# A change to a kernel

A Trainium2 kernel in raw Bass. Each change is traced through the code before it is run; then its result is given, and at the end why.

## The inputs

From the reference program:

~~~python
kernel_name = 'mk_xattn_seq_d1_seqx_r8_9db978'
~~~

The reference program's inputs, by name, type and shape:

~~~text
x: float32 [8, 56, 256]
ctx_2048: float32 [8, 1500, 256]
L0_xattn_ln1_scale: float32 [256]
L0_xattn_ln1_offset: float32 [256]
L0_xattn_wq1: float32 [256, 2048]
L0_xattn_bq1: float32 [2048]
L0_xattn_wk1: float32 [256, 2048]
L0_xattn_bk1: float32 [2048]
L0_xattn_wv1: float32 [256, 2048]
L0_xattn_bv1: float32 [2048]
L0_xattn_wo1: float32 [2048, 256]
L0_xattn_bo1: float32 [256]
L0_xattn_bias_k1: float32 [1, 1, 16, 128]
L0_xattn_bias_v1: float32 [1, 1, 16, 128]
L0_xattn_ln2_scale: float32 [256]
L0_xattn_ln2_offset: float32 [256]
L0_xattn_wq2: float32 [256, 2048]
L0_xattn_bq2: float32 [2048]
L0_xattn_wk2: float32 [256, 2048]
L0_xattn_bk2: float32 [2048]
L0_xattn_wv2: float32 [256, 2048]
L0_xattn_bv2: float32 [2048]
L0_xattn_wo2: float32 [2048, 256]
L0_xattn_bo2: float32 [256]
L0_xattn_bias_k2: float32 [1, 1, 16, 128]
L0_xattn_bias_v2: float32 [1, 1, 16, 128]
L0_xattn_ln_mlp_scale: float32 [256]
L0_xattn_ln_mlp_offset: float32 [256]
L0_xattn_w_fc1: float32 [256, 1024]
L0_xattn_b_fc1: float32 [1024]
L0_xattn_w_fc2: float32 [1024, 256]
L0_xattn_b_fc2: float32 [256]
~~~

## The kernel

This version passes the check below. Parts that the changes do not touch are left out, as marked.

~~~python
import concourse.bass as bass
from concourse import mybir
from contextlib import ExitStack
F32 = mybir.dt.float32
F32R = mybir.dt.float32r
ALU = mybir.AluOpType
ACT = mybir.ActivationFunctionType
X = mybir.AxisListType.X
ds = bass.ds
LAYERS, B, Q, D, H, K, T, F = 2, 8, 56, 256, 16, 128, 1500, 1024
P = 128
DC = D // P
ROWS = B * Q
RG = 4
RGP = ROWS // RG
FLAT = Q * H
TILES = FLAT // P
TQ = P // H
NT = B * TILES
CT = 125
NCT = T // CT
GRP = 4
NG = NCT // GRP
PIECES = 4
PCT = NCT // PIECES
PT_COLS = T // PIECES
BANK = 512
SPANS = [(0, BANK), (BANK, 2 * BANK), (2 * BANK, T)]
FT = F // P
QUADS = H // 4
JOBS = 2 * H
SCALE = float(K) ** -0.5
LN_EPS = 1e-5
HI, LO = 0, 1
TERMS = ((HI, HI), (HI, LO), (LO, HI))
COL_LN = 0
COL_BQ = COL_LN + 3 * 2 * DC
COL_BV = COL_BQ + LAYERS * H
COL_B1 = COL_BV + LAYERS * H
N_COLS = COL_B1 + FT
INIT = 4
LN_CHAIN = 4
EXTRA = 80
SPREAD = (TQ - 1) * H
def build(nc, x_rows, ctx_nat, ctx_tr, weights, cols, out_bias, head_rows, value_rows,
          ident_in, mask_in, pick_in, spread_in, dk_rows, out):
    stack = ExitStack()
    with stack:
# ... lines 49 to 56 left out
        def sem(name):
            return stack.enter_context(nc.semaphore(name))
# ... lines 59 to 66 left out
        col = sb("col", [P, N_COLS], F32)
        bo = sb("bo", [RGP, 3, D], F32)
        lb = sb("lb", [P, NT], F32)
# ... lines 70 to 76 left out
        g_cols = sb("g_cols", [P, DC, H], F32)
# ... lines 78 to 102 left out
        qs = sb("qs", [P, 2, DC, P], F32R)
# ... lines 104 to 108 left out
        N_TR, N_NAT = DC * 2 * T, NCT * 2 * D
# ... lines 110 to 116 left out
        ht32 = sb("ht32", [P, DC, ROWS], F32)
        ht = sb("ht", [P, 2, DC, ROWS], F32R)
# ... lines 119 to 137 left out
        logits = stack.enter_context(nc.psum_tensor("logits", [P, 3 * BANK], F32))
        single = [stack.enter_context(nc.psum_tensor(f"bank{i}", [P, BANK], F32)) for i in range(3, 8)]
        bank = [logits[:, i * BANK:(i + 1) * BANK] for i in range(3)] + [t[:, :] for t in single]
        TP = [bank[3], bank[4], bank[7]]
        O_BANK, OT_BANK = bank[5], bank[6]
        LN_BANK = [bank[6], bank[7]]
        Q_BANK = [bank[3], bank[4], bank[2], bank[7]]
        QP_BANK = [[bank[5], bank[6]], [bank[0], bank[1]]]
        C_BANK = [bank[3], bank[4], bank[6], bank[7]]
        Y_BANK = [bank[0], bank[1], bank[2], bank[5]]
# ... lines 148 to 151 left out
        cq_step, cq_ready, dv_ready = sem("cq_step"), sem("cq_ready"), sem("dv_ready")
        nat_in, tr_in = sem("nat_in"), sem("tr_in")
        nat_hi, nat_lo, tr_hi, tr_lo = sem("nat_hi"), sem("nat_lo"), sem("tr_hi"), sem("tr_lo")
        w_in = [sem(f"w_in{u}") for u in range(4)]
        w_hi, w_lo, w_used = sem("w_hi"), sem("w_lo"), sem("w_used")
        hrow_in, dk_ready, dk_written, dk_in = sem("hrow_in"), sem("dk_ready"), sem("dk_written"), sem("dk_in")
        gp_ready, gp_used = sem("gp_ready"), sem("gp_used")
        ln_stats, ln_aggr, ln_chain, ln_pow = sem("ln_stats"), sem("ln_aggr"), sem("ln_chain"), sem("ln_pow")
        xn_ready, xt_mm = sem("xn_ready"), sem("xt_mm")
        h32_ready, h_hi, h_lo = sem("h32_ready"), sem("h_hi"), sem("h_lo")
        q_mm, q_hi, q_lo = sem("q_mm"), sem("q_hi"), sem("q_lo")
        qp_mm, qp_out0, qp_out1 = sem("qp_mm"), sem("qp_out0"), sem("qp_out1")
        lb_mm, lb_rows_ready, lb_spread, lb_ready = (
            sem("lb_mm"), sem("lb_rows_ready"), sem("lb_spread"), sem("lb_ready"))
        qs_hi, qs_lo = sem("qs_hi"), sem("qs_lo")
        s_mm = sem("s_mm")
        mx_step, max_ready = sem("mx_step"), sem("max_ready")
        exp_done, pe_done = sem("exp_done"), sem("pe_done")
        den_ready, rden_ready, pn_ready = sem("den_ready"), sem("rden_ready"), sem("pn_ready")
        tp_mm, pt_hi, pt_lo = sem("tp_mm"), sem("pt_hi"), sem("pt_lo")
        pv_mm, onlo_ready, on_ready = sem("pv_mm"), sem("onlo_ready"), sem("on_ready")
        ot_mm, ot_out = sem("ot_mm"), sem("ot_out")
        pn_picked = sem("pn_picked")
        dv80_step, p80_hi, p80_lo = sem("dv80_step"), sem("p80_hi"), sem("p80_lo")
        pm_ready, oth_hi, oth_lo = sem("pm_ready"), sem("oth_hi"), sem("oth_lo")
        c_mm, c_hi, c_lo, g32_ready = sem("c_mm"), sem("c_hi"), sem("c_lo"), sem("g32_ready")
        y_mm, xb_ready, x_ready = sem("y_mm"), sem("xb_ready"), sem("x_ready")
        out_written = sem("out_written")
        settled = sem("settled")
        N_CONSTS = 9
        def settle(eng):
            eng.sem_inc(settled, 1)
        started_by = {
            "pe": [w_used, xt_mm, q_mm, qp_mm, lb_mm, lb_spread, s_mm, tp_mm, pv_mm, ot_mm, pn_picked, c_mm, y_mm],
            "act": [w_hi, h_hi, q_hi, qp_out0, exp_done, pe_done, pt_hi, onlo_ready, ot_out, p80_hi, oth_hi, c_hi,
                    g32_ready],
            "dve": [x_ready, ln_stats, ln_aggr, ln_chain, xn_ready, h32_ready, h_lo, dk_ready, cq_step, cq_ready,
                    dv_ready, gp_ready, gp_used, q_lo, qp_out1, lb_rows_ready, nat_hi, tr_hi, lb_ready, mx_step, max_ready,
                    den_ready, rden_ready, pn_ready, pt_lo, on_ready, p80_lo, oth_lo, c_lo, xb_ready],
            "pool": [zeroed, setup_step, nat_lo, tr_lo, w_lo, ln_pow, qs_hi, qs_lo, dv80_step, pm_ready],
        }
        def start(eng, name):
            for counter in started_by[name]:
                eng.sem_inc(counter, INIT)
        qt_flat = qt[:].rearrange("p c b f -> p c (b f)")
        def head_rows_of(h):
            return qt[:].rearrange("p c b (q h) -> p c (b q) h", h=H)[:, :, :, ds(h, 1)].rearrange(
                "p c r a -> p c (r a)")
        def ctx_tr_part(slot, half, part, lo, hi):
            at = (half * 2 + part) * T
            return ctx[:, ds(slot, 1), at + lo:at + hi].rearrange("p a t -> p (a t)")
        def ctx_nat_tile(slot, t, width):
            at = N_TR + t * 2 * D
            return ctx[0:CT, ds(slot, 1), at:at + width].rearrange("p a t -> p (a t)")
        def as_f32(ap):
            return ap.bitcast(F32)
        def piece_views(slot, p):
            nat = ctx[0:CT, ds(slot, 1), ds(p * (PCT * 2 * D) + N_TR, PCT * 2 * D)].rearrange(
                "p a (t c d) -> p (a t) c d", t=PCT, c=2)
            tr = ctx[:, ds(slot, 1), 0:N_TR].rearrange("p a (c h t) -> p (a c) h t", c=DC, h=2)
            return nat, tr[:, :, :, ds(p * PT_COLS, PT_COLS)]
# ... lines 213 to 222 left out
            def load_nat(batch, n, p):
                sp.wait_ge(nat_lo, INIT + n)
                settle(sp)
                sp.dma_start(nat_stage[:], ctx_nat[ds(batch, 1), ds(p, 1)].rearrange(
                    "a b t c d -> (a b t) c d")).then_inc(nat_in, 16)
            def load_tr(batch, n, p):
                sp.wait_ge(tr_lo, INIT + n)
                settle(sp)
                sp.dma_start(tr_stage[:], ctx_tr[ds(batch, 1), ds(p, 1)].rearrange(
                    "a b p c t -> (a b p) c t")).then_inc(tr_in, 16)
# ... lines 233 to 283 left out
        def _(pool):
            def weight_lo(job, u):
                pool.wait_ge(w_hi, INIT + job + 1)
                settle(pool)
                nc.gpsimd.tensor_tensor(w[u][:, LO, :], w_raw[u][:], as_f32(w[u][:, HI, :]),
                                        ALU.subtract).then_inc(w_lo, 1)
            def nat_part_lo(slot, n, p):
                nat, _ = piece_views(slot, p)
                pool.wait_ge(nat_hi, INIT + n + 1)
                settle(pool)
                nc.gpsimd.tensor_tensor(nat[:, :, LO, :], nat_stage[:], as_f32(nat[:, :, HI, :]),
                                        ALU.subtract).then_inc(nat_lo, 1)
            def tr_part_lo(slot, n, p):
                _, tr = piece_views(slot, p)
                pool.wait_ge(tr_hi, INIT + n + 1)
                settle(pool)
                nc.gpsimd.tensor_tensor(tr[:, :, LO, :], tr_stage[:], as_f32(tr[:, :, HI, :]),
                                        ALU.subtract).then_inc(tr_lo, 1)
            def split_q(tile, n):
                src = qt_flat[:, :, ds(tile * P, P)]
                nc.gpsimd.tensor_copy(qs[:, HI], src).then_inc(qs_hi, 1)
                pool.wait_ge(qs_hi, INIT + n + 1)
                settle(pool)
                nc.gpsimd.tensor_tensor(qs[:, LO], src, as_f32(qs[:, HI]), ALU.subtract).then_inc(qs_lo, 1)
            def norm(m):
                pool.wait_ge(ln_chain, INIT + m * LN_CHAIN + 1)
                settle(pool)
                nc.gpsimd.tensor_tensor(ln_y[:], ln_v[:], minus_half[:], ALU.pow).then_inc(ln_pow, 1)
# ... lines 312 to 319 left out
            with pool.Fori(0, LAYERS) as l:
# ... lines 321 to 324 left out
                            nat_part_lo(0, l * (B * PIECES) + quad, quad)
                    tr_part_lo(0, l * (B * PIECES) + quad, quad)
                for u in range(2):
                    weight_lo(l * JOBS + (H + u), u)
                nat_part_lo(0, l * (B * PIECES) + PIECES - 1, PIECES - 1)
                tr_part_lo(0, l * (B * PIECES) + PIECES - 1, PIECES - 1)
                pool.wait_ge(qp_out0, INIT + (l + 1) * H)
                pool.wait_ge(qp_out1, INIT + (l + 1) * H)
                settle(pool)
                split_q(0, l * NT)
                pool.wait_ge(s_mm, INIT + (l * NT + 1) * 3)
                settle(pool)
                split_q(1, l * NT + 1)
                def next_q(b, r):
                    n = l * NT + b * TILES + (r + 2)
                    pool.wait_ge(s_mm, INIT + n * 3)
                    settle(pool)
                    split_q(b * TILES + (r + 2), n)
                next_q(0, 0)
                with pool.Fori(0, B - 1) as b:
                    for r in range(1, TILES + 1):
                        next_q(b, r)
                        if r <= PIECES:
                            piece = ((b + 1) & 1, l * (B * PIECES) + b * PIECES + PIECES + r - 1, r - 1)
                            nat_part_lo(*piece)
                            tr_part_lo(*piece)
                for r in range(1, TILES - 2):
                    next_q(B - 1, r)
                pool.wait_ge(pv_mm, INIT + (l + 1) * NT)
                settle(pool)
                pool.wait_ge(dv_ready, INIT + 1)
                dv_l = dv[:, ds(l, 1), :].rearrange("p a k -> p (a k)")
                nc.gpsimd.tensor_copy(dv80[:], dv_l).then_inc(dv80_step, 1)
                pool.wait_ge(dv80_step, INIT + l * 2 + 1)
                settle(pool)
                nc.gpsimd.tensor_tensor(dv80[32:64], dv_l[32:64], as_f32(dv80[32:64]),
                                        ALU.subtract).then_inc(dv80_step, 1)
                pool.wait_ge(dv80_step, INIT + l * 2 + 2)
                def mask_extra(h, s, free):
# ... lines 364 to 380 left out
            for u in range(4):
                weight_lo(LAYERS * JOBS + 4 + u, u)
        @block.tensor
        def _(pe):
            mm = nc.tensor.matmul
            def norm_transposes(m):
                pe.wait_ge(xn_ready, INIT + m * RG + RG)
                settle(pe)
                for c in range(DC):
                    for g in range(RG):
                        last = nc.tensor.transpose(LN_BANK[c][:, g * RGP:(g + 1) * RGP],
                                                   xn[:, g, c * P:(c + 1) * P], ident[0:RGP, 0:RGP])
                    last.then_inc(xt_mm, 1)
            def project(out_bank, u, moving, more):
                for c in range(DC):
                    for a, m in TERMS:
                        last = mm(out_bank, w[u][:, a, c * P:(c + 1) * P], moving(m, c),
                                  start=(c == 0 and (a, m) == (HI, HI)),
                                  stop=(not more and c == DC - 1 and (a, m) == (LO, HI)))
                return last
            def queries(u, n, job):
                pe.wait_ge(w_lo, INIT + job + 1)
                pe.wait_ge(q_lo, INIT + n - 3)
                project(Q_BANK[u][:, 0:ROWS], u, lambda m, c: ht[:, m, c, :], False).then_inc(q_mm, 1)
            def carried_queries(u, n):
                bank_of = QP_BANK[u % 2]
                pe.wait_ge(q_lo, INIT + n + 1)
                pe.wait_ge(qp_out0, INIT + n - 1)
                pe.wait_ge(qp_out1, INIT + n - 1)
                for c in range(DC):
                    for a, m in TERMS:
                        last = mm(bank_of[c][:, 0:ROWS], w[u][:, a, D + c * P:D + (c + 1) * P], qh[u][:, m, :],
                                  start=(a, m) == (HI, HI), stop=(a, m) == (LO, HI))
                    last.then_inc(qp_mm if c == 0 else w_used, 1)
            def exp_transposes(g, n):
                for j in range(GRP):
                    t = g * GRP + j
                    last = nc.tensor.transpose(TP[g][0:CT, j * P:(j + 1) * P], e[:, t * CT:(t + 1) * CT], ident[:])
                last.then_inc(tp_mm, 1)
            def logit_bank(k, slot):
                lo, hi = SPANS[k]
                terms = [(c, a, m) for c in range(DC) for a, m in TERMS]
                for c, a, m in terms:
                    last = mm(logits[:, lo:hi], qs[:, a, c, :], ctx_tr_part(slot, c, m, lo, hi),
                              start=(c, a, m) == terms[0], stop=(c, a, m) == terms[-1])
                last.then_inc(s_mm, 1)
            def weighted_context(slot, n):
                pe.wait_ge(on_ready, INIT + n)
                for g in range(NG):
                    pe.wait_ge(pt_lo, INIT + n * NG + g + 1)
                    for j in range(GRP):
# ... lines 432 to 434 left out
                        last = mm(O_BANK[:, 0:D], pt[:, LO, g, j * P:(j + 1) * P], ctx_nat_tile(slot, t, D),
                                  start=False, stop=(t == NCT - 1), skip_group_check=True)
                last.then_inc(pv_mm, 1)
            def context_transposes(n):
                pe.wait_ge(on_ready, INIT + n + 1)
                pe.wait_ge(ot_out, INIT + n)
                for c in range(DC):
                    last = nc.tensor.transpose(OT_BANK[:, c * P:(c + 1) * P], on[:, c * P:(c + 1) * P], ident[:])
                last.then_inc(ot_mm, 1)
            def head_context(u, n, job, extra):
                s = u % 2
                pe.wait_ge(w_lo, INIT + job + 1)
                pe.wait_ge(c_lo, INIT + n - 3)
                if extra:
                    pe.wait_ge(oth_lo, INIT + n + 1)
                    project(C_BANK[u][:, 0:ROWS], u, lambda m, c: oth[s][:, m, c, :], True)
                    pe.wait_ge(pm_ready, INIT + n + 1)
                    mm(C_BANK[u][:, 0:ROWS], dv80[:], pm[s][:], start=False, stop=True).then_inc(c_mm, 1)
                else:
                    project(C_BANK[u][:, 0:ROWS], u, lambda m, c: ht[:, m, c, :], False).then_inc(c_mm, 1)
            def output_rows(u, n, first, last_head):
                pe.wait_ge(c_lo, INIT + n + 1)
                for g in range(RG):
                    rows = slice(g * RGP, (g + 1) * RGP)
                    for a, m in TERMS:
                        last = mm(Y_BANK[g][0:RGP, 0:D], cs[u][:, a, rows], w[u][:, m, D:2 * D],
                                  start=first and (a, m) == (HI, HI), stop=last_head and (a, m) == (LO, HI))
                    if last_head and g < RG - 1:
                        last.then_inc(y_mm, 1)
                last.then_inc(w_used, 1)
            def output_quad(n, job, extra, first, last_quad):
                for u in range(4):
                    if not (last_quad and u >= 2):
                        head_context((u + 2) % 4, n + (u + 2), job + (u + 2), extra)
                    output_rows(u, n + u, first and u == 0, last_quad and u == 3)
            start(pe, "pe")
            pe.wait_ge(consts_in, 16 * N_CONSTS)
            norm_transposes(0)
            with pe.Fori(0, LAYERS) as l:
                pe.wait_ge(h_lo, INIT + l * DC + DC)
                settle(pe)
                def query_quad(quad, last_quad):
                    for u in range(4):
                        if not (last_quad and u >= 2):
                            queries((u + 2) % 4, l * H + quad * 4 + (u + 2), l * JOBS + quad * 4 + (u + 2))
                        carried_queries(u, l * H + quad * 4 + u)
                for u in range(2):
                    queries(u, l * H + u, l * JOBS + u)
                query_quad(0, False)
                with pe.Fori(1, QUADS - 1) as quad:
                    query_quad(quad, False)
                query_quad(QUADS - 1, True)
                pe.wait_ge(gp_used, INIT + (l + 1) * H)
                settle(pe)
                for c in range(DC):
                    last = mm(bank[7][0:H, 0:ROWS], g_cols[:, c, :], ht32[:, c, :], start=(c == 0), stop=(c == DC - 1))
                last.then_inc(lb_mm, 1)
                tiles = l * NT
                pe.wait_ge(qs_lo, INIT + tiles + 1)
                pe.wait_ge(tr_lo, INIT + l * (B * PIECES) + PIECES)
                for k in range(3):
                    logit_bank(k, 0)
                pe.wait_ge(lb_rows_ready, INIT + l + 1)
                settle(pe)
                by_query = lb_rows[:].rearrange("h (t e) -> h t e", e=TQ)
                for j in range(TQ):
                    at = SPREAD - j * H
                    last = mm(bank[6][:, 0:NT], spread[:, at:at + P], by_query[:, :, j],
                              start=(j == 0), stop=(j == TQ - 1))
                last.then_inc(lb_spread, 1)
                def row_tile(tile, slot, next_slot, new_batch, has_next, has_before):
                    n = tiles + tile
                    pe.wait_ge(exp_done, INIT + n + 1)
                    pe.wait_ge(pt_lo, INIT + n * NG)
                    if has_next:
                        pe.wait_ge(qs_lo, INIT + n + 2)
                    if new_batch is not None:
                        pe.wait_ge(tr_lo, INIT + l * (B * PIECES) + new_batch * PIECES + PIECES)
                    for k in range(NG):
                        exp_transposes(k, n)
                        if has_next:
                            logit_bank(k, next_slot)
                        if has_before and k == 0:
                            context_transposes(n - 1)
                    weighted_context(slot, n)
# ... lines 520 to 526 left out
                context_transposes(tiles + NT - 1)
                pe.wait_ge(pn_ready, INIT + tiles + NT)
                settle(pe)
                for j in range(TQ):
                    last = mm(bank[7][0:EXTRA, j * NT:(j + 1) * NT], pick[:, j, :], pn_extra[:],
                              start=(j == 0), stop=True, skip_group_check=True)
                last.then_inc(pn_picked, 1)
                heads, jobs = l * H, l * JOBS + H
                for u in range(2):
                    head_context(u, heads + u, jobs + u, True)
                output_quad(heads, jobs, True, True, False)
                with pe.Fori(1, QUADS - 1) as quad:
                    output_quad(heads + quad * 4, jobs + quad * 4, True, False, False)
                output_quad(heads + 4 * (QUADS - 1), jobs + 4 * (QUADS - 1), True, False, True)
                norm_transposes(l + 1)
            pe.wait_ge(h_lo, INIT + LAYERS * DC + DC)
            for u in range(2):
                head_context(u, LAYERS * H + u, LAYERS * JOBS + u, False)
            output_quad(LAYERS * H, LAYERS * JOBS, False, True, False)
            output_quad(LAYERS * H + 4, LAYERS * JOBS + 4, False, False, True)
        @block.scalar
        def _(act):
            go = nc.scalar.activation
            def weight_hi(job, u, n_raw):
                act.wait_ge(w_in[u], n_raw * 16 + 16)
                act.wait_ge(w_used, INIT + job - 3)
                go(w[u][:, HI, :], w_raw[u][:], ACT.Copy).then_inc(w_hi, 1)
            def norm(m):
                for c in range(DC):
                    act.wait_ge(h32_ready, INIT + m * DC + c + 1)
                    go(ht[:, HI, c, :], ht32[:, c, :], ACT.Copy).then_inc(h_hi, 1)
            def exponentials(tile, n):
                at = ds(tile, 1)
                act.wait_ge(max_ready, INIT + n + 1)
                go(e[:, 0:T], logits[:, 0:T], ACT.Exp, bias=neg_max[:, at],
                   accum_out=row_sum[:, at]).then_inc(exp_done, 1)
                go(p_extra[:, at], lb[:, at], ACT.Exp, bias=neg_max[:, at]).then_inc(pe_done, 1)
            def transposed_context(tile, n):
                act.wait_ge(ot_mm, INIT + n + 1)
                go(qt_flat[:, :, ds(tile * P, P)], OT_BANK[:, 0:D].rearrange("p (c r) -> p c r", c=DC),
                   ACT.Copy).then_inc(ot_out, 1)
            start(act, "act")
            act.wait_ge(consts_in, 16 * N_CONSTS)
            for u in range(4):
                act.wait_ge(w_in[u], 16)
                go(w[u][:, HI, :], w_raw[u][:], ACT.Copy).then_inc(w_hi, 1)
            norm(0)
            with act.Fori(0, LAYERS) as l:
                def query_hi(u, h):
                    act.wait_ge(q_mm, INIT + l * H + h + 1)
                    go(qh[u][:, HI, :], Q_BANK[u][:, 0:ROWS], ACT.Identity,
                       bias=col[:, ds(l * H + h + COL_BQ, 1)]).then_inc(q_hi, 1)
                def query_quad(quad, last_quad):
                    for u in range(4):
                        h = quad * 4 + u
                        if not (last_quad and u >= 2):
                            query_hi((u + 2) % 4, quad * 4 + (u + 2))
                        act.wait_ge(qp_mm, INIT + l * H + h + 1)
                        go(head_rows_of(h)[:, 0], QP_BANK[u % 2][0][:, 0:ROWS],
                           ACT.Copy, scale=SCALE).then_inc(qp_out0, 1)
                        if not (last_quad and u >= 2):
                            weight_hi(l * JOBS + quad * 4 + (u + 4), u, l * 8 + quad + 1)
                for u in range(2):
                    query_hi(u, u)
                with act.Fori(0, QUADS - 1) as quad:
                    query_quad(quad, False)
                query_quad(QUADS - 1, True)
                tiles = l * NT
                act.wait_ge(lb_ready, INIT + l + 1)
                exponentials(0, tiles)
                def row_tile(b, r, has_next, has_before):
                    n = tiles + b * TILES + r
                    for g in range(NG):
                        act.wait_ge(tp_mm, INIT + n * NG + g + 1)
                        go(pt[:, HI, g, :], TP[g][0:CT, :], ACT.Copy).then_inc(pt_hi, 1)
                        if g == 1 and has_before:
                            transposed_context(b * TILES + (r - 1), n - 1)
                    if has_next:
                        exponentials(b * TILES + (r + 1), n + 1)
                    act.wait_ge(pv_mm, INIT + n + 1)
                    act.wait_ge(rden_ready, INIT + n + 1)
                    act.wait_ge(on_ready, INIT + n)
                    go(on_lo[:], O_BANK[:, D:2 * D], ACT.Copy, scale=rden[:, ds(b * TILES + r, 1)]).then_inc(
                        onlo_ready, 1)
                row_tile(0, 0, True, False)
# ... lines 612 to 618 left out
                def context_hi(h, s, free):
                    act.wait_ge(c_mm, INIT + free)
                    go(oth[s][:, HI], head_rows_of(h), ACT.Copy).then_inc(oth_hi, 1)
                def head_context(u, h):
                    act.wait_ge(c_mm, INIT + l * H + h + 1)
                    go(cs[u][:, HI, :], C_BANK[u][:, 0:ROWS], ACT.Identity,
                       bias=col[:, ds(l * H + h + COL_BV, 1)]).then_inc(c_hi, 1)
# ... lines 626 to 635 left out
                def output_quad(quad, last_quad):
                    for u in range(4):
                        if not (last_quad and u >= 2):
                            head_context((u + 2) % 4, quad * 4 + (u + 2))
                        if not last_quad:
                            context_hi(quad * 4 + (u + 4), u % 2, l * H + quad * 4 + (u + 3))
                        weight_hi(l * JOBS + quad * 4 + (H + 4 + u), u, l * 8 + quad + 5)
# ... lines 643 to 659 left out
        def _(dve):
            V = nc.vector
            def norm(m):
                base = m * LN_CHAIN
                for g in range(RG):
                    dve.wait_ge(x_ready, INIT + m * RG)
                    V.bn_stats(ln_stat[:, g, :], xres[:, g, :]).then_inc(ln_stats, 1)
                for g in range(RG):
                    dve.wait_ge(ln_stats, INIT + m * RG + g + 1)
                    settle(dve)
                    V.bn_aggr(ln_mv[:, g, :], ln_stat[:, g, :]).then_inc(ln_aggr, 1)
                dve.wait_ge(ln_aggr, INIT + m * RG + RG)
                V.tensor_scalar(ln_v[:], ln_mv[:, :, 1], LN_EPS, None, ALU.add).then_inc(ln_chain, 1)
                dve.wait_ge(ln_pow, INIT + m + 1)
                V.scalar_tensor_tensor(ln_t[:], ln_v[:], -0.5, ln_y[:], ALU.mult, ALU.mult).then_inc(ln_chain, 1)
                dve.wait_ge(ln_chain, INIT + base + 2)
                V.tensor_tensor(ln_u[:], ln_t[:], ln_y[:], ALU.mult).then_inc(ln_chain, 1)
                dve.wait_ge(ln_chain, INIT + base + 3)
                V.scalar_tensor_tensor(ln_r[:], ln_u[:], 1.5, ln_y[:], ALU.add, ALU.mult).then_inc(ln_chain, 1)
                dve.wait_ge(ln_chain, INIT + base + 4)
                for g in range(RG):
                    V.tensor_scalar(xn[:, g, :], xres[:, g, :], ln_mv[:, g, 0:1], ln_r[:, g:g + 1],
                                    ALU.subtract, ALU.mult).then_inc(xn_ready, 1)
                for c in range(DC):
                    dve.wait_ge(xt_mm, INIT + m * DC + c + 1)
                    at = m * (2 * DC) + (COL_LN + c)
                    V.tensor_scalar(ht32[:, c, :], LN_BANK[c][:, 0:ROWS], col[:, ds(at, 1)], col[:, ds(at + DC, 1)],
                                    ALU.mult, ALU.add).then_inc(h32_ready, 1)
                for c in range(DC):
                    dve.wait_ge(h_hi, INIT + m * DC + c + 1)
                    V.tensor_tensor(ht[:, LO, c, :], ht32[:, c, :], as_f32(ht[:, HI, c, :]),
                                    ALU.subtract).then_inc(h_lo, 1)
                for g in range(RG):
                    V.tensor_tensor(xres[:, g, :], xres[:, g, :], bo[:, ds(m, 1), :].rearrange(
                        "p a d -> p (a d)"), ALU.add).then_inc(xb_ready, 1)
            def nat_part_hi(slot, n, p):
                nat, _ = piece_views(slot, p)
                dve.wait_ge(nat_in, n * 16 + 16)
                V.tensor_copy(nat[:, :, HI, :], nat_stage[:]).then_inc(nat_hi, 1)
            def tr_part_hi(slot, n, p):
                _, tr = piece_views(slot, p)
                dve.wait_ge(tr_in, n * 16 + 16)
                V.tensor_copy(tr[:, :, HI, :], tr_stage[:]).then_inc(tr_hi, 1)
            def bank_max(k, n):
                dve.wait_ge(s_mm, INIT + n * 3 + k + 1)
                lo, hi = SPANS[k]
                V.tensor_reduce(mx[:, k:k + 1], logits[:, lo:hi], X, ALU.max).then_inc(mx_step, 1)
            def part_max(tile, n):
                dve.wait_ge(mx_step, INIT + n * 4 + 2)
                V.tensor_scalar(mx[:, 3:4], mx[:, 0:1], mx[:, 1:2], lb[:, ds(tile, 1)],
                                ALU.max, ALU.max).then_inc(mx_step, 1)
            def row_max(tile, n):
                dve.wait_ge(mx_step, INIT + n * 4 + 4)
                V.tensor_scalar(neg_max[:, ds(tile, 1)], mx[:, 2:3], mx[:, 3:4], -1.0,
                                ALU.max, ALU.mult).then_inc(max_ready, 1)
# ... lines 715 to 723 left out
            def output_sum(m, jobs):
                dve.wait_ge(xb_ready, INIT + m * RG + RG)
                for g in range(RG):
                    if g < RG - 1:
                        dve.wait_ge(y_mm, INIT + m * (RG - 1) + g + 1)
                    else:
                        dve.wait_ge(w_used, INIT + jobs)
                    V.tensor_tensor(xres[:, g, :], Y_BANK[g][0:RGP, 0:D], xres[:, g, :], ALU.add).then_inc(x_ready, 1)
# ... lines 732 to 741 left out
            with dve.Fori(0, LAYERS) as l:
                def key_bias_product(h, u, n_raw):
                    s = u % 2
                    dve.wait_ge(w_in[u], n_raw * 16 + 16)
                    V.tensor_tensor(g_prod[s][:], w_raw[u][:, 0:DC * K].rearrange("p (c k) -> p c k", c=DC),
                                    dk_all[:, ds(h * K, K)].rearrange("p (a k) -> p a k", a=1).to_broadcast(
                                        [P, DC, K]), ALU.mult).then_inc(gp_ready, 1)
                    dve.wait_ge(gp_ready, INIT + l * H + h + 1)
                    V.tensor_reduce(g_cols[:, :, ds(h, 1)], g_prod[s][:], X, ALU.add).then_inc(gp_used, 1)
                def query_lo(u, h):
                    dve.wait_ge(q_hi, INIT + l * H + h + 1)
                    V.scalar_tensor_tensor(qh[u][:, LO, :], Q_BANK[u][:, 0:ROWS], col[:, ds(l * H + h + COL_BQ, 1)],
                                           as_f32(qh[u][:, HI, :]), ALU.add, ALU.subtract).then_inc(q_lo, 1)
                def query_quad(quad, last_quad):
                    for u in range(4):
                        h = quad * 4 + u
                        if not (last_quad and u >= 2):
                            query_lo((u + 2) % 4, quad * 4 + (u + 2))
                            key_bias_product(quad * 4 + (u + 2), (u + 2) % 4, l * 8 + quad + (u + 2) // 4)
                        if u == 1:
                            nat_part_hi(0, l * (B * PIECES) + quad, quad)
                        if u == 3:
                            tr_part_hi(0, l * (B * PIECES) + quad, quad)
                        dve.wait_ge(w_used, INIT + l * JOBS + h + 1)
                        V.tensor_scalar(head_rows_of(h)[:, 1], QP_BANK[u % 2][1][:, 0:ROWS], SCALE, None,
                                        ALU.mult).then_inc(qp_out1, 1)
                dve.wait_ge(dk_in, l * 16 + 16)
                settle(dve)
                for u in range(2):
                    query_lo(u, u)
                    key_bias_product(u, u, l * 8)
                with dve.Fori(0, QUADS - 1) as quad:
                    query_quad(quad, False)
                query_quad(QUADS - 1, True)
                dve.wait_ge(lb_mm, INIT + l + 1)
                dve.wait_ge(cq_ready, INIT + 1)
                V.tensor_scalar(lb_rows[:], bank[7][0:H, 0:ROWS], cq[:, ds(l, 1)], SCALE,
                                ALU.add, ALU.mult).then_inc(lb_rows_ready, 1)
                tiles = l * NT
                for k in range(2):
                    bank_max(k, tiles)
                dve.wait_ge(lb_spread, INIT + l + 1)
                V.tensor_copy(lb[:], bank[6][:, 0:NT]).then_inc(lb_ready, 1)
                dve.wait_ge(lb_ready, INIT + l + 1)
                part_max(0, tiles)
                bank_max(2, tiles)
                row_max(0, tiles)
                def row_tile(b, r, has_next, piece=None):
                    n = tiles + b * TILES + r
                    for g in range(NG):
                        dve.wait_ge(pt_hi, INIT + n * NG + g + 1)
                        V.tensor_tensor(pt[:, LO, g, :], TP[g][0:CT, :], as_f32(pt[:, HI, g, :]),
                                        ALU.subtract).then_inc(pt_lo, 1)
                        if has_next:
                            bank_max(g, n + 1)
                            if g == 1:
                                part_max(b * TILES + (r + 1), n + 1)
                    if has_next:
                        row_max(b * TILES + (r + 1), n + 1)
                    denominators(b * TILES + r, n)
                    if piece is not None:
                        nat_part_hi(*piece)
                        tr_part_hi(*piece)
                    dve.wait_ge(onlo_ready, INIT + n + 1)
                    dve.wait_ge(ot_mm, INIT + n)
                    V.scalar_tensor_tensor(on[:], O_BANK[:, 0:D], rden[:, ds(b * TILES + r, 1)], on_lo[:],
                                           ALU.mult, ALU.add).then_inc(on_ready, 1)
# ... lines 809 to 815 left out
                def context_lo(h, s):
                    dve.wait_ge(oth_hi, INIT + l * H + h + 1)
                    V.tensor_tensor(oth[s][:, LO], head_rows_of(h), as_f32(oth[s][:, HI]),
                                    ALU.subtract).then_inc(oth_lo, 1)
                def head_context(u, h):
                    dve.wait_ge(c_hi, INIT + l * H + h + 1)
                    V.scalar_tensor_tensor(cs[u][:, LO, :], C_BANK[u][:, 0:ROWS], col[:, ds(l * H + h + COL_BV, 1)],
                                           as_f32(cs[u][:, HI, :]), ALU.add, ALU.subtract).then_inc(c_lo, 1)
                for s in range(2):
                    context_lo(s, s)
                dve.wait_ge(p80_hi, INIT + l + 1)
                p80_l = p80[64:EXTRA].rearrange("p (t e) -> p t e", e=TQ)
                V.tensor_tensor(p80_l, bank[7][64:EXTRA, 0:ROWS].rearrange("p (e t) -> p t e", e=TQ),
                                as_f32(p80_l), ALU.subtract).then_inc(p80_lo, 1)
                for u in range(2):
                    head_context(u, u)
                    context_lo(u + 2, u)
                def output_quad(quad, last_quad):
                    for u in range(4):
                        if not (last_quad and u >= 2):
                            head_context((u + 2) % 4, quad * 4 + (u + 2))
                        if not last_quad:
                            context_lo(quad * 4 + (u + 4), u % 2)
                with dve.Fori(0, QUADS - 1) as quad:
                    output_quad(quad, False)
                output_quad(QUADS - 1, True)
                output_sum(l, (l + 1) * JOBS)
                norm(l + 1)
            for f in range(FT):
                dve.wait_ge(c_hi, INIT + LAYERS * H + f + 1)
                V.tensor_tensor(cs[f % 4][:, LO, :], g32[f % 2][:], as_f32(cs[f % 4][:, HI, :]),
                                ALU.subtract).then_inc(c_lo, 1)
            output_sum(LAYERS, LAYERS * JOBS + FT)
def kernel(**inputs):
    import numpy as np
    import concourse.bacc as bacc
    from concourse.bass_utils import run_bass_kernel_spmd as run
    a = {k.removeprefix("L0_xattn_"): np.asarray(v) for k, v in inputs.items()}
    def both(name):
        return np.stack([a[f"{name}1"], a[f"{name}2"]])
    def wide(wm):
        return wm.reshape(DC, P, -1, P).transpose(2, 1, 0, 3).reshape(-1, P, D)
    def pack(first, second):
        return np.concatenate([first, second], axis=2)
    tiles = []
    for n in "12":
        tiles.append(pack(wide(a["wq" + n]), a["wk" + n].reshape(D, H, K).transpose(1, 2, 0)))
        tiles.append(pack(wide(a["wv" + n]), a["wo" + n].reshape(H, K, D)))
    tiles.append(pack(wide(a["w_fc1"]), a["w_fc2"].reshape(FT, P, D)))
    norms = [a[n + part].reshape(DC, P) for n in ("ln1", "ln2", "ln_mlp") for part in ("_scale", "_offset")]
    cols = np.concatenate([*norms, both("bq").reshape(-1, P), both("bv").reshape(-1, P),
                           a["b_fc1"].reshape(FT, P)]).T
    bias_k, bias_v = both("bias_k").reshape(LAYERS, H, K), both("bias_v").reshape(LAYERS, H, K)
    bk, bv, bq = (both(n).reshape(LAYERS, H, K) for n in ("bk", "bv", "bq"))
    ctx_in = a["ctx_2048"]
    mask = np.zeros((EXTRA, H), np.float32)
    for g in range(3):
        mask[32 * g:32 * g + H] = np.eye(H, dtype=np.float32)
    pick = np.zeros((P, TQ, EXTRA), np.float32)
    for j in range(TQ):
        for g in range(3):
            pick[j * H:(j + 1) * H, j, 32 * g:32 * g + H] = np.eye(H, dtype=np.float32)
    spread = np.zeros((H, SPREAD + P), np.float32)
    spread[:, SPREAD:SPREAD + H] = np.eye(H, dtype=np.float32)
    arrays = {
        "x_rows": a["x"].reshape(RG, RGP, D).transpose(1, 0, 2),
        "ctx_nat": ctx_in.reshape(B, PIECES, PCT, CT, D).transpose(0, 1, 3, 2, 4),
        "ctx_tr": ctx_in.reshape(B, PIECES, PT_COLS, DC, P).transpose(0, 1, 4, 3, 2),
        "weights": np.concatenate(tiles),
        "cols": cols,
        "out_bias": np.stack([a["bo1"], a["bo2"], a["b_fc2"]]),
        "head_rows": np.stack([bias_k, bk, bq]).transpose(2, 0, 1, 3),
        "value_rows": np.stack([bias_v, bv]).transpose(2, 0, 1, 3),
        "ident_in": np.eye(P, dtype=np.float32),
        "mask_in": mask,
        "pick_in": pick,
        "spread_in": spread,
    }
    arrays = {k: np.ascontiguousarray(v) for k, v in arrays.items()}
    nc = bacc.Bacc("TRN2", target_bir_lowering=False, num_devices=1)
    aps = {k: nc.dram_tensor(k, v.shape, F32, kind="ExternalInput").ap() for k, v in arrays.items()}
    out = nc.dram_tensor("out_rows", (RGP, RG, D), F32, kind="ExternalOutput").ap()
    dk_rows = nc.dram_tensor("dk_rows", (LAYERS, H * K), F32, kind="Internal").ap()
    build(nc, **aps, dk_rows=dk_rows, out=out)
    got = run(nc, [arrays], core_ids=[0]).results[0]["out_rows"]
    return got.transpose(1, 0, 2).reshape(B, Q, D)
~~~

## The check

Each version is built for the chip and then run in the instruction-level simulator with its race detector on. The run must end, and the outputs must be finite and agree with the reference within bounds. A version can fail by a data race, a semaphore race, a deadlock, NaN or inf, wrong values, a read of memory that it has not written, or a refusal by the build. The simulator fills memory that was never written with NaN and refuses most reads of bytes that still belong to an earlier tile. The race detector takes semaphore waits and drains, with what follows from them, as order. Queue order serves between TensorE's matmuls and transposes, except in the row-tile case below; on another engine it does not order a compute instruction's write after an earlier compute instruction's read, whatever the distance. It also counts as data races, when nothing orders them, two engines on one PSUM bank and 32-partition quadrant, reads included; two matmuls from different row tiles of one tiling mode into one bank and quadrant; and two Pool instructions in which different Q7 cores both read or both write the same 16 partitions, the cores being counted from each operand's start partition. A wait on an engine's compute instruction covers its earlier compute instructions. Most reads of SBUF or PSUM bytes last written under another tensor's name are refused, padding included.

## Change 1, to the kernel above

~~~diff
--- before.py
+++ after.py
@@ -160,10 +160,11 @@
         xn_ready, xt_mm = sem("xn_ready"), sem("xt_mm")
         h32_ready, h_hi, h_lo = sem("h32_ready"), sem("h_hi"), sem("h_lo")
         q_mm, q_hi, q_lo = sem("q_mm"), sem("q_hi"), sem("q_lo")
-        qp_mm, qp_out0, qp_out1 = sem("qp_mm"), sem("qp_out0"), sem("qp_out1")
+        qp_mm, qp_out = sem("qp_mm"), sem("qp_out")
         lb_mm, lb_rows_ready, lb_spread, lb_ready = (
             sem("lb_mm"), sem("lb_rows_ready"), sem("lb_spread"), sem("lb_ready"))
         qs_hi, qs_lo = sem("qs_hi"), sem("qs_lo")
+        first_qs_hi, first_qs_lo = sem("first_qs_hi"), sem("first_qs_lo")
         s_mm = sem("s_mm")
         mx_step, max_ready = sem("mx_step"), sem("max_ready")
         exp_done, pe_done = sem("exp_done"), sem("pe_done")
@@ -183,10 +184,10 @@
             eng.sem_inc(settled, 1)
         started_by = {
             "pe": [w_used, xt_mm, q_mm, qp_mm, lb_mm, lb_spread, s_mm, tp_mm, pv_mm, ot_mm, pn_picked, c_mm, y_mm],
-            "act": [w_hi, h_hi, q_hi, qp_out0, exp_done, pe_done, pt_hi, onlo_ready, ot_out, p80_hi, oth_hi, c_hi,
+            "act": [w_hi, h_hi, q_hi, qp_out, first_qs_hi, exp_done, pe_done, pt_hi, onlo_ready, ot_out, p80_hi, oth_hi, c_hi,
                     g32_ready],
             "dve": [x_ready, ln_stats, ln_aggr, ln_chain, xn_ready, h32_ready, h_lo, dk_ready, cq_step, cq_ready,
-                    dv_ready, gp_ready, gp_used, q_lo, qp_out1, lb_rows_ready, nat_hi, tr_hi, lb_ready, mx_step, max_ready,
+                    dv_ready, gp_ready, gp_used, q_lo, first_qs_lo, lb_rows_ready, nat_hi, tr_hi, lb_ready, mx_step, max_ready,
                     den_ready, rden_ready, pn_ready, pt_lo, on_ready, p80_lo, oth_lo, c_lo, xb_ready],
             "pool": [zeroed, setup_step, nat_lo, tr_lo, w_lo, ln_pow, qs_hi, qs_lo, dv80_step, pm_ready],
         }
@@ -328,18 +329,14 @@
                     weight_lo(l * JOBS + (H + u), u)
                 nat_part_lo(0, l * (B * PIECES) + PIECES - 1, PIECES - 1)
                 tr_part_lo(0, l * (B * PIECES) + PIECES - 1, PIECES - 1)
-                pool.wait_ge(qp_out0, INIT + (l + 1) * H)
-                pool.wait_ge(qp_out1, INIT + (l + 1) * H)
-                settle(pool)
-                split_q(0, l * NT)
                 pool.wait_ge(s_mm, INIT + (l * NT + 1) * 3)
                 settle(pool)
-                split_q(1, l * NT + 1)
+                split_q(1, l * (NT - 1))
                 def next_q(b, r):
                     n = l * NT + b * TILES + (r + 2)
                     pool.wait_ge(s_mm, INIT + n * 3)
                     settle(pool)
-                    split_q(b * TILES + (r + 2), n)
+                    split_q(b * TILES + (r + 2), l * (NT - 1) + b * TILES + (r + 1))
                 next_q(0, 0)
                 with pool.Fori(0, B - 1) as b:
                     for r in range(1, TILES + 1):
@@ -384,29 +381,31 @@
         def _(pe):
             mm = nc.tensor.matmul
             def norm_transposes(m):
-                pe.wait_ge(xn_ready, INIT + m * RG + RG)
-                settle(pe)
-                for c in range(DC):
-                    for g in range(RG):
+                for g in range(RG):
+                    pe.wait_ge(xn_ready, INIT + m * RG + g + 1)
+                    settle(pe)
+                    for c in range(DC):
                         last = nc.tensor.transpose(LN_BANK[c][:, g * RGP:(g + 1) * RGP],
                                                    xn[:, g, c * P:(c + 1) * P], ident[0:RGP, 0:RGP])
-                    last.then_inc(xt_mm, 1)
-            def project(out_bank, u, moving, more):
+                        if g == RG - 1:
+                            last.then_inc(xt_mm, 1)
+            def project(out_bank, u, moving, more, new_h=None):
                 for c in range(DC):
+                    if new_h is not None:
+                        pe.wait_ge(h_lo, INIT + new_h * DC + c + 1)
                     for a, m in TERMS:
                         last = mm(out_bank, w[u][:, a, c * P:(c + 1) * P], moving(m, c),
                                   start=(c == 0 and (a, m) == (HI, HI)),
                                   stop=(not more and c == DC - 1 and (a, m) == (LO, HI)))
                 return last
-            def queries(u, n, job):
+            def queries(u, n, job, new_h=None):
                 pe.wait_ge(w_lo, INIT + job + 1)
                 pe.wait_ge(q_lo, INIT + n - 3)
-                project(Q_BANK[u][:, 0:ROWS], u, lambda m, c: ht[:, m, c, :], False).then_inc(q_mm, 1)
+                project(Q_BANK[u][:, 0:ROWS], u, lambda m, c: ht[:, m, c, :], False, new_h).then_inc(q_mm, 1)
             def carried_queries(u, n):
                 bank_of = QP_BANK[u % 2]
                 pe.wait_ge(q_lo, INIT + n + 1)
-                pe.wait_ge(qp_out0, INIT + n - 1)
-                pe.wait_ge(qp_out1, INIT + n - 1)
+                pe.wait_ge(qp_out, INIT + 2 * (n - 1))
                 for c in range(DC):
                     for a, m in TERMS:
                         last = mm(bank_of[c][:, 0:ROWS], w[u][:, a, D + c * P:D + (c + 1) * P], qh[u][:, m, :],
@@ -441,7 +440,7 @@
                 for c in range(DC):
                     last = nc.tensor.transpose(OT_BANK[:, c * P:(c + 1) * P], on[:, c * P:(c + 1) * P], ident[:])
                 last.then_inc(ot_mm, 1)
-            def head_context(u, n, job, extra):
+            def head_context(u, n, job, extra, new_h=None):
                 s = u % 2
                 pe.wait_ge(w_lo, INIT + job + 1)
                 pe.wait_ge(c_lo, INIT + n - 3)
@@ -451,7 +450,7 @@
                     pe.wait_ge(pm_ready, INIT + n + 1)
                     mm(C_BANK[u][:, 0:ROWS], dv80[:], pm[s][:], start=False, stop=True).then_inc(c_mm, 1)
                 else:
-                    project(C_BANK[u][:, 0:ROWS], u, lambda m, c: ht[:, m, c, :], False).then_inc(c_mm, 1)
+                    project(C_BANK[u][:, 0:ROWS], u, lambda m, c: ht[:, m, c, :], False, new_h).then_inc(c_mm, 1)
             def output_rows(u, n, first, last_head):
                 pe.wait_ge(c_lo, INIT + n + 1)
                 for g in range(RG):
@@ -471,30 +470,29 @@
             pe.wait_ge(consts_in, 16 * N_CONSTS)
             norm_transposes(0)
             with pe.Fori(0, LAYERS) as l:
-                pe.wait_ge(h_lo, INIT + l * DC + DC)
-                settle(pe)
+                def extra_logits():
+                    pe.wait_ge(gp_used, INIT + (l + 1) * H)
+                    settle(pe)
+                    for c in range(DC):
+                        last = mm(bank[7][0:H, 0:ROWS], g_cols[:, c, :], ht32[:, c, :],
+                                  start=(c == 0), stop=(c == DC - 1))
+                    last.then_inc(lb_mm, 1)
                 def query_quad(quad, last_quad):
                     for u in range(4):
                         if not (last_quad and u >= 2):
                             queries((u + 2) % 4, l * H + quad * 4 + (u + 2), l * JOBS + quad * 4 + (u + 2))
+                        if last_quad and u == 3:
+                            extra_logits()
                         carried_queries(u, l * H + quad * 4 + u)
                 for u in range(2):
-                    queries(u, l * H + u, l * JOBS + u)
+                    queries(u, l * H + u, l * JOBS + u, l if u == 0 else None)
                 query_quad(0, False)
                 with pe.Fori(1, QUADS - 1) as quad:
                     query_quad(quad, False)
                 query_quad(QUADS - 1, True)
-                pe.wait_ge(gp_used, INIT + (l + 1) * H)
-                settle(pe)
-                for c in range(DC):
-                    last = mm(bank[7][0:H, 0:ROWS], g_cols[:, c, :], ht32[:, c, :], start=(c == 0), stop=(c == DC - 1))
-                last.then_inc(lb_mm, 1)
                 tiles = l * NT
-                pe.wait_ge(qs_lo, INIT + tiles + 1)
-                pe.wait_ge(tr_lo, INIT + l * (B * PIECES) + PIECES)
-                for k in range(3):
-                    logit_bank(k, 0)
                 pe.wait_ge(lb_rows_ready, INIT + l + 1)
+                pe.wait_ge(qp_out, INIT + (l + 1) * (2 * H))
                 settle(pe)
                 by_query = lb_rows[:].rearrange("h (t e) -> h t e", e=TQ)
                 for j in range(TQ):
@@ -502,12 +500,16 @@
                     last = mm(bank[6][:, 0:NT], spread[:, at:at + P], by_query[:, :, j],
                               start=(j == 0), stop=(j == TQ - 1))
                 last.then_inc(lb_spread, 1)
+                pe.wait_ge(first_qs_lo, INIT + l + 1)
+                pe.wait_ge(tr_lo, INIT + l * (B * PIECES) + PIECES)
+                for k in range(3):
+                    logit_bank(k, 0)
                 def row_tile(tile, slot, next_slot, new_batch, has_next, has_before):
                     n = tiles + tile
                     pe.wait_ge(exp_done, INIT + n + 1)
                     pe.wait_ge(pt_lo, INIT + n * NG)
                     if has_next:
-                        pe.wait_ge(qs_lo, INIT + n + 2)
+                        pe.wait_ge(qs_lo, INIT + l * (NT - 1) + tile + 1)
                     if new_batch is not None:
                         pe.wait_ge(tr_lo, INIT + l * (B * PIECES) + new_batch * PIECES + PIECES)
                     for k in range(NG):
@@ -539,9 +541,8 @@
                     output_quad(heads + quad * 4, jobs + quad * 4, True, False, False)
                 output_quad(heads + 4 * (QUADS - 1), jobs + 4 * (QUADS - 1), True, False, True)
                 norm_transposes(l + 1)
-            pe.wait_ge(h_lo, INIT + LAYERS * DC + DC)
             for u in range(2):
-                head_context(u, LAYERS * H + u, LAYERS * JOBS + u, False)
+                head_context(u, LAYERS * H + u, LAYERS * JOBS + u, False, LAYERS if u == 0 else None)
             output_quad(LAYERS * H, LAYERS * JOBS, False, True, False)
             output_quad(LAYERS * H + 4, LAYERS * JOBS + 4, False, False, True)
         @block.scalar
@@ -553,8 +554,10 @@
                 go(w[u][:, HI, :], w_raw[u][:], ACT.Copy).then_inc(w_hi, 1)
             def norm(m):
                 for c in range(DC):
-                    act.wait_ge(h32_ready, INIT + m * DC + c + 1)
-                    go(ht[:, HI, c, :], ht32[:, c, :], ACT.Copy).then_inc(h_hi, 1)
+                    at = m * (2 * DC) + (COL_LN + c)
+                    act.wait_ge(xt_mm, INIT + m * DC + c + 1)
+                    go(ht[:, HI, c, :], LN_BANK[c][:, 0:ROWS], ACT.Identity, bias=col[:, ds(at + DC, 1)],
+                       scale=col[:, ds(at, 1)]).then_inc(h_hi, 1)
             def exponentials(tile, n):
                 at = ds(tile, 1)
                 act.wait_ge(max_ready, INIT + n + 1)
@@ -582,8 +585,11 @@
                         if not (last_quad and u >= 2):
                             query_hi((u + 2) % 4, quad * 4 + (u + 2))
                         act.wait_ge(qp_mm, INIT + l * H + h + 1)
-                        go(head_rows_of(h)[:, 0], QP_BANK[u % 2][0][:, 0:ROWS],
-                           ACT.Copy, scale=SCALE).then_inc(qp_out0, 1)
+                        for c in range(DC):
+                            if c == 1:
+                                act.wait_ge(w_used, INIT + l * JOBS + h + 1)
+                            go(head_rows_of(h)[:, c], QP_BANK[u % 2][c][:, 0:ROWS],
+                               ACT.Copy, scale=SCALE).then_inc(qp_out, 1)
                         if not (last_quad and u >= 2):
                             weight_hi(l * JOBS + quad * 4 + (u + 4), u, l * 8 + quad + 1)
                 for u in range(2):
@@ -591,6 +597,9 @@
                 with act.Fori(0, QUADS - 1) as quad:
                     query_quad(quad, False)
                 query_quad(QUADS - 1, True)
+                act.wait_ge(qp_out, INIT + (l + 1) * (2 * H))
+                act.wait_ge(gp_used, INIT + (l + 1) * H)
+                go(qs[:, HI], qt_flat[:, :, 0:P], ACT.Copy).then_inc(first_qs_hi, 1)
                 tiles = l * NT
                 act.wait_ge(lb_ready, INIT + l + 1)
                 exponentials(0, tiles)
@@ -685,10 +694,11 @@
                     at = m * (2 * DC) + (COL_LN + c)
                     V.tensor_scalar(ht32[:, c, :], LN_BANK[c][:, 0:ROWS], col[:, ds(at, 1)], col[:, ds(at + DC, 1)],
                                     ALU.mult, ALU.add).then_inc(h32_ready, 1)
-                for c in range(DC):
+                    dve.wait_ge(h32_ready, INIT + m * DC + c + 1)
                     dve.wait_ge(h_hi, INIT + m * DC + c + 1)
                     V.tensor_tensor(ht[:, LO, c, :], ht32[:, c, :], as_f32(ht[:, HI, c, :]),
                                     ALU.subtract).then_inc(h_lo, 1)
+            def add_bias(m):
                 for g in range(RG):
                     V.tensor_tensor(xres[:, g, :], xres[:, g, :], bo[:, ds(m, 1), :].rearrange(
                         "p a d -> p (a d)"), ALU.add).then_inc(xb_ready, 1)
@@ -762,9 +772,6 @@
                             nat_part_hi(0, l * (B * PIECES) + quad, quad)
                         if u == 3:
                             tr_part_hi(0, l * (B * PIECES) + quad, quad)
-                        dve.wait_ge(w_used, INIT + l * JOBS + h + 1)
-                        V.tensor_scalar(head_rows_of(h)[:, 1], QP_BANK[u % 2][1][:, 0:ROWS], SCALE, None,
-                                        ALU.mult).then_inc(qp_out1, 1)
                 dve.wait_ge(dk_in, l * 16 + 16)
                 settle(dve)
                 for u in range(2):
@@ -778,10 +785,13 @@
                 V.tensor_scalar(lb_rows[:], bank[7][0:H, 0:ROWS], cq[:, ds(l, 1)], SCALE,
                                 ALU.add, ALU.mult).then_inc(lb_rows_ready, 1)
                 tiles = l * NT
+                dve.wait_ge(first_qs_hi, INIT + l + 1)
+                V.tensor_tensor(qs[:, LO], qt_flat[:, :, 0:P], as_f32(qs[:, HI]),
+                                ALU.subtract).then_inc(first_qs_lo, 1)
+                dve.wait_ge(lb_spread, INIT + l + 1)
+                V.tensor_copy(lb[:], bank[6][:, 0:NT]).then_inc(lb_ready, 1)
                 for k in range(2):
                     bank_max(k, tiles)
-                dve.wait_ge(lb_spread, INIT + l + 1)
-                V.tensor_copy(lb[:], bank[6][:, 0:NT]).then_inc(lb_ready, 1)
                 dve.wait_ge(lb_ready, INIT + l + 1)
                 part_max(0, tiles)
                 bank_max(2, tiles)
@@ -830,6 +840,7 @@
                 for u in range(2):
                     head_context(u, u)
                     context_lo(u + 2, u)
+                add_bias(l)
                 def output_quad(quad, last_quad):
                     for u in range(4):
                         if not (last_quad and u >= 2):
@@ -845,6 +856,8 @@
                 dve.wait_ge(c_hi, INIT + LAYERS * H + f + 1)
                 V.tensor_tensor(cs[f % 4][:, LO, :], g32[f % 2][:], as_f32(cs[f % 4][:, HI, :]),
                                 ALU.subtract).then_inc(c_lo, 1)
+                if f == 1:
+                    add_bias(LAYERS)
             output_sum(LAYERS, LAYERS * JOBS + FT)
 def kernel(**inputs):
     import numpy as np
~~~

### Trace

1. Hunks in order.
- Semaphores: `qp_out0` and `qp_out1` merge into `qp_out`; `first_qs_hi` (ACT) and `first_qs_lo` (DVE) are new, and the start lists change to match.
- Pool: `split_q(0, ...)` goes with its two waits, and later splits count `l * (NT - 1)`.
- `norm_transposes`: loops swapped, a wait per `g`; touches banks 6 and 7 and `xt_mm`.
- `project`, `queries`, `head_context`: `h_lo` is waited on per `c`. `carried_queries` waits on `qp_out` with doubled counts.
- `extra_logits` moves before the last `carried_queries`; the bank 6 spread moves before the first logits.
- ACT `norm`: reads `LN_BANK[c]` after `xt_mm` in place of `ht32` after `h32_ready`.
- ACT evacuates both QP banks and writes the first `qs[:, HI]`.
- DVE: loops in `norm` merge, `add_bias` is split off, the qp copy leaves, the first `qs[:, LO]` arrives, and the `lb` copy moves up.

2. Constants. Q=56 and H=16 give FLAT=896, TILES=7, NT=56. INIT is 4, DC is 2, RG is 4 and ROWS is 448.

3. Pool counts. Tiles 1 to 55 are split on Pool, 55 per layer. `split_q(1, l * (NT - 1))` has index 0 at l=0. `next_q(0, 0)` is tile 2, index 1. The last, `next_q(7, 4)`, is tile 55, index 54. Layer 1 starts at 55. PE, in row tile `tile`, waits for `INIT + l * (NT - 1) + tile + 1`: tile 0 waits for 5, which is tile 1's split. At tile 54 it waits for 59, the 55th. The counts agree.

4. First `qs`. ACT waits for `qp_out` at 4+32 in layer 0, with 16 heads of two increments each. It writes `qs[:, HI]`; DVE waits on `first_qs_hi` and writes `qs[:, LO]`; PE waits on `first_qs_lo`. Pool then overwrites `qs` only after `s_mm` reaches 7, when all three logit banks have been computed. In layer 1, does ACT overwrite `qs` before the last readers finish? Those readers are layer 0's tile 55 matmuls, and layer 1's `qp_mm` comes from later TensorE instructions, so the wait on it covers them.

5. `carried_queries`. For n=0 the wait is 4-2=2 and for n=1 it is 4; both hold at once. For n=2 it is 6: head 0's two copies are done, so banks 5 and 6 are free. For n=31 it is 64: 30 heads, through head 29. ACT's second copy waits for `w_used` at `INIT + l * JOBS + h + 1`, the increment on the c=1 matmul. No cycle shows: the ACT copy of head h itself waits only for `carried_queries` of head h.

6. `extra_logits`. It writes `bank[7][0:H, 0:ROWS]`, and bank 7 is `Q_BANK[3]`. Is head 15's query still being read there? `gp_used` at `INIT + 16` is incremented after `key_bias_product(15)`, issued on DVE after `query_lo` of head 15, which itself followed `q_hi`. A wait on a compute instruction covers the earlier compute instructions of its engine, so the bank is free. DVE's path to product 15 needs no carried matmul of head 15, so no deadlock arises. `ht32` was complete before `h_lo`.

7. Spread. Bank 6 is `QP_BANK[0][1]`. PE waits for `qp_out` at `INIT + (l + 1) * (2 * H)` before writing it, so ACT's reads are over. Logits write banks 0 to 2 afterwards, with the same cover. DVE copies `lb` after `lb_spread`, before its bank maxima, and PE does not wait on `lb` for its first logits. This closes.

8. `norm_transposes`. For m=0: g=0 waits for 5, g=1 for 6, g=2 for 7, g=3 for 8. Columns 0:112, 112:224, 224:336 and 336:448 of banks 6 and 7 are filled. At g=3, c=0 increments `xt_mm` to 5 and c=1 to 6. While a reader takes bank 6 at value 5, PE may still write bank 7, a different bank. That is fine.

9. Readers of `LN_BANK[0]`, m=0. ACT: `act.wait_ge(xt_mm, INIT + m * DC + c + 1)`, value 5, then `go(ht[:, HI, c, :], LN_BANK[c][:, 0:ROWS], ACT.Identity, ...)`. DVE: `dve.wait_ge(xt_mm, INIT + m * DC + c + 1)`, value 5, then `V.tensor_scalar(ht32[:, c, :], LN_BANK[c][:, 0:ROWS], ...)`. Both are released by the same increment and both read bank 6 on all 128 partitions. Is either ordered behind the other?

10. ACT no longer waits on `h32_ready`; only DVE waits on it now: `dve.wait_ge(h32_ready, INIT + m * DC + c + 1)`. DVE's wait on `h_hi` stands after its own bank read. So no edge runs from DVE's read to ACT's, nor from ACT's to DVE's. The Trainium skill's PSUM page says two different engines on one bank and quadrant at once collide, reads against reads included, with ScalarE-read and VectorE-read named. The check counts exactly this pair as a data race.

11. c=1 has the same pattern on bank 7. DVE's wait for `h_hi` at 5 orders its bank 7 read after ACT's first instruction only; ACT's c=1 read of bank 7 needs just `xt_mm` at 6. Unordered again. It repeats at m=1 and m=2.

12. Other operands. The ACT scale and bias are `[128,1]` columns of `col`, loaded before `consts_in`; `at` and `at + DC` match DVE's scale and offset, so the value is right. ACTIVATE computes scale times input plus bias, and SBUF pointer operands are allowed. `ht` is overwritten after `xt_mm`, which follows earlier PE reads of it. No build refusal shows.

13. `add_bias(l)` writes `xres` after `norm(l)` has read it for `xn`. The `xt_mm` waits follow PE's waits on every `xn_ready`, so those reads are ordered before it. `output_sum` still waits for `xb_ready`. For the MLP, it runs at f=1, before `output_sum(LAYERS, ...)`. Closed.

14. Weighing. The counts, the first `qs` and the moved matmuls hold. The certain fault is the unordered pair of PSUM reads of `LN_BANK[c]` by ACT and DVE. It is met in `norm(0)`, before the layer loop, and exists on every schedule because no semaphore path joins the two reads. The values themselves would agree in a simulator without collisions, so the expected first report is a data race on bank 6.

Verdict before the run: it fails with a data race (chance of passing: 3 in 100).

### Result

The version failed with a data race.

~~~text
PsumBankConflict: PSUM bank conflict (core 0): Activation READ(bank6) and the earlier DVE READ(bank6) both use PSUM bank 6, partitions 0-31, and nothing orders them: the earlier instruction is DVE instruction #18 and engine Activation is only synchronized with DVE instructions through #17.
Prior Instruction I-4850 : DVE TensorScalarPtr wait:S[xt_mm]>=5 out=[dt.float32@ht32_97_set:[[896, 128], [1, 448]]] in=[dt.float32@bank6_set:[[512, 128], [1, 448]], dt.float32@col_58_set:[[84, 128], [1, 1]], dt.float32@col_58_set+2:[[84, 128], [1, 1]]] op0=AluOpType.mult reverse0=False op1=AluOpType.add reverse1=False apply_transpose=False is_tensor_scalar_addr=False is_scalar_tensor_tensor=False is_tensor_tensor_scan=False negate_second_output=False  update:S[h32_ready]++1
Current Instruction I-3639 : ACT Activation wait:S[xt_mm]>=5 out=[dt.float32r@ht_98_set:[[1792, 128], [1, 448]]] in=[dt.float32@bank6_set:[[512, 128], [1, 448]], dt.float32@col_58_set+2:[[84, 128], [1, 1]], dt.float32@col_58_set:[[84, 128], [1, 1]], 0] func=ActivationFunctionType.Identity  update:S[h_hi]++1
~~~

## Trying a fix

Steps 9 to 11 found this. I-4850 is DVE's `ht32` read and I-3639 is ACT's `ht` read, both released by `xt_mm` >= 5; ACT knows DVE only through #17, not #18. DVE must wait on `h_hi` before reading `LN_BANK[c]`, which keeps ACT's direct read.

~~~diff
--- before.py
+++ after.py
@@ -692,9 +692,9 @@
                 for c in range(DC):
                     dve.wait_ge(xt_mm, INIT + m * DC + c + 1)
+                    dve.wait_ge(h_hi, INIT + m * DC + c + 1)
                     at = m * (2 * DC) + (COL_LN + c)
                     V.tensor_scalar(ht32[:, c, :], LN_BANK[c][:, 0:ROWS], col[:, ds(at, 1)], col[:, ds(at + DC, 1)],
                                     ALU.mult, ALU.add).then_inc(h32_ready, 1)
                     dve.wait_ge(h32_ready, INIT + m * DC + c + 1)
-                    dve.wait_ge(h_hi, INIT + m * DC + c + 1)
                     V.tensor_tensor(ht[:, LO, c, :], ht32[:, c, :], as_f32(ht[:, HI, c, :]),
                                     ALU.subtract).then_inc(h_lo, 1)
~~~

ACT's read of each bank now completes before DVE's read, for both values of `c` and all three norms. ACT waits only on `xt_mm`, so no cycle arises, and no count changes. The moved wait still covers the later read of `ht[:, HI]`. The risk is a second fault hidden behind `norm(0)`, in the moved `extra_logits`, spread or first `qs`; their recounted waits appear to close, so passing is likely. Chance of passing: 83 in 100.

The patched version passed the check.

The pass confirms that ordering DVE's bank read behind ACT's cures the fault, with all of the change's other reorderings in place; nothing was run on a chip. ACT's direct read of `LN_BANK[c]` stays. The patch gives up the overlap of the two reads of one bank, which the check forbids anyway. The line removed is the same wait that the added line places earlier. I-4850 and I-3639 both read bank 6: `ht32` and `ht` are the tensors that they write, not the ones that they read. No other printed place needs mending.

## Why change 1 failed

The deciding rule is in the stated check and on the Trainium skill's PSUM page: two engines on one bank and 32-partition quadrant must be ordered, reads included. Before the change, ACT waited for `h32_ready` and copied from `ht32` in SBUF, so DVE alone read the bank.

A run on a chip could give wrong values where the two reads overlap in time: with overlapping streams the page gives ScalarE-read with VectorE-read as raising `PSUM_COLLISION` on 20 of 20 executes, mostly with wrong data.

The trace in hindsight. Steps 9 and 10 decided it, and both hold. The bank 7 pair of step 11 also follows from the code, but no message shows it; the patched version orders that pair too, since DVE's wait on `h_hi` now precedes its read for each `c`. That version keeps the rest of the change, so its pass settles, for the simulator, the doubts about `first_qs_hi`, the `qp_out` counts, `extra_logits` and `add_bias` in steps 3 to 8 and 13. Step 12's statement that `col` is loaded before `consts_in` rests on left-out lines.

To carry over. When a change makes a second engine read a PSUM bank directly in place of the first engine's SBUF copy, look for a path of waits or drains that orders the two reads if they share a 32-partition quadrant. A shared wait on the producing matmul orders neither reader against the other.
